# A change to a kernel

A Trainium2 kernel in raw Bass. Each change is traced through the code before it is run; then its result is given, and at the end why.

## The inputs

From the reference program:

~~~python
kernel_name = 'mk_hybrid_d2_jaxref_r8_256fc8'
~~~

The reference program's inputs, by name, type and shape:

~~~text
L0_attn_a_x: float32 [2, 1024, 128]
L0_attn_a_w_in: float32 [384, 128]
L0_attn_a_w_out: float32 [128, 128]
L0_attn_b_norm1_w: float32 [128]
L0_attn_b_norm2_w: float32 [128]
L0_attn_b_g_wq: float32 [128, 128]
L0_attn_b_g_kv_down: float32 [128, 32]
L0_attn_b_g_k_up: float32 [32, 32]
L0_attn_b_g_v_up: float32 [32, 32]
L0_attn_b_g_wo: float32 [128, 128]
L0_attn_b_l_wq: float32 [128, 128]
L0_attn_b_l_wk: float32 [128, 32]
L0_attn_b_l_wv: float32 [128, 32]
L0_attn_b_l_wo: float32 [128, 128]
L0_ffn_w_freq_real: float32 [128, 128]
L0_ffn_w_freq_imag: float32 [128, 128]
L0_ffn_bias: float32 [128]
L1_attn_a_W: float32 [128, 128]
L1_attn_a_b: float32 [128]
L1_attn_b_sf_w: float32 [128, 128]
L1_attn_b_sf_b: float32 [128]
L1_attn_b_mask: float32 [128, 128]
L1_attn_b_wq: float32 [128, 128]
L1_attn_b_bq: float32 [128]
L1_attn_b_wk: float32 [128, 128]
L1_attn_b_bk: float32 [128]
L1_attn_b_wv: float32 [128, 128]
L1_attn_b_bv: float32 [128]
L1_attn_b_wo: float32 [128, 128]
L1_attn_b_bo: float32 [128]
L1_attn_b_ff1_w: float32 [512, 128]
L1_attn_b_ff1_b: float32 [512]
L1_attn_b_ff2_w: float32 [128, 512]
L1_attn_b_ff2_b: float32 [128]
L1_attn_b_g1: float32 [128]
L1_attn_b_b1: float32 [128]
L1_attn_b_g2: float32 [128]
L1_attn_b_b2: float32 [128]
L1_attn_b_g3: float32 [128]
L1_attn_b_b3: float32 [128]
L1_ffn_input_ids: int32 [2, 64]
L1_ffn_gate_w: float32 [16, 128]
L1_ffn_gate_b: float32 [16]
L1_ffn_w13: float32 [16, 128, 128]
L1_ffn_w2: float32 [16, 128, 64]
L1_ffn_w13_s: float32 [128, 128]
L1_ffn_w2_s: float32 [128, 64]
~~~

## The kernel

This version passes the check below. Parts that the changes do not touch are left out, as marked.

~~~python
from contextlib import ExitStack
import numpy as np
import concourse.bass as bass
from concourse import mybir
F32 = mybir.dt.float32
BF16 = mybir.dt.bfloat16
BF16_NP = mybir.dt.np(BF16)
ALU = mybir.AluOpType
ACT = mybir.ActivationFunctionType
AX = mybir.AxisListType
B, S, E = 2, 1024, 128
T = B * S
CH = 512
NC = T // CH
CB = S // CH
P = 128
H, D = 16, E // 16
KVH = 4
G = 4
NG = H // G
KT = S // P
VW = 2 * D
ROWS = 9 * D
PAD = 64
SL = S + PAD
XROWS = 16
WIN_A, WIN_L = 64, 32
W_A, W_L = P + WIN_A, P + WIN_L
NEG = -1e30
SCALE = float(1.0 / np.sqrt(np.float32(D)))
NE, INTER, TOPK = 16, 64, 4
ROUTE = 2.5
NPAIR = NE // 2
FF = 4 * E
NORMS = 13
LANE = 20
AW, AG, AL, AR = 0, 1, 2, 3
GQA = (False, True, True, False)
ROPE = (False, True, True, False)
U_AW, U_F0, U_AG, U_AL, U_F1, U_LOC, U_M0, U_SF, U_AR, U_FF, U_M1 = range(11)
R_AW, R_AG, R_AL, R_LOC, R_AR = range(5)
RECIP_OF = {AW: R_AW, AG: R_AG, AL: R_AL, AR: R_AR}
WCOLS = [
# ... lines 44 to 51 left out
VCOLS = ["n1", "n2", "f_b", "loc_b", "sf_b", "r_bq", "r_bk", "r_bo", "ff1_b0", "ff1_b1", "ff1_b2", "ff1_b3",
         "ff2_b", "g1", "b1", "g2", "b2", "g3", "b3"]
CCOLS = [("dft_c", 128), ("dft_s", 128), ("dft_ns", 128), ("idft_c", 128), ("idft_ns", 128), ("ident", 128),
         ("center", 128), ("mean", 128), ("ones", 128), ("head_q", 128), ("head_k", 32), ("offdiag", 128),
         ("near", P * (2 * KT - 1))]
BCOLS = [("ident", 128), ("band_q", 2 * W_A), ("band_a", 2 * W_A), ("band_l", 2 * W_L), ("causal", 128),
         ("spread", NPAIR * 128)]
def columns(spec):
    at, out = 0, {}
    for name, n in spec:
        out[name] = (at, at + n)
        at += n
    return out, at
WAT, WN = columns(WCOLS)
CAT, CN = columns(CCOLS)
BAT, BN = columns(BCOLS)
VAT = {name: i for i, name in enumerate(VCOLS)}
def build(nc, xt, wp, vp, cp, bp, rope_q, rope_k, bias_q, bias_k, out):
    ctx = ExitStack()
    with ctx:
        def sb(name, shape, dt):
            return ctx.enter_context(nc.sbuf_tensor(name, shape, dt))
        def sem(name):
            return ctx.enter_context(nc.semaphore(name))
# ... lines 76 to 82 left out
        eps = sb("eps", [P, 2], F32)
        fm = sb("fm", [P, 128], F32)
        g_kv = sb("g_kv", [P, 96], F32)
        ropeq = sb("ropeq", [P, 2, S], F32)
        ropek = sb("ropek", [KVH * D, 2, S], F32)
# ... lines 88 to 101 left out
        wbf = work[:, 0:12 * CH].bitcast(BF16).rearrange("p (t b i s) -> p t b i s", t=2, b=B, i=3)
        qf = work[:, 12 * CH:14 * CH].rearrange("p (m s) -> p m s", m=2)
        rem = work[:, 14 * CH:16 * CH].rearrange("p (m s) -> p m s", m=2)
        rope_t = aux[:].rearrange("p (m k s) -> p m k s", m=2, k=3)
# ... lines 106 to 116 left out
        ps = ctx.enter_context(nc.psum_tensor("ps", [P, 8, CH], F32))
        def bank(i):
            return ps[:, i, :]
        def two(i):
            return ps[:, i:i + 2, :].rearrange("p a s -> p (a s)")
        def w_(name, rows=P):
            a, b = WAT[name]
            return wsb[0:rows, a:b]
        def c_(name, rows=P):
            a, b = CAT[name]
            return csb[0:rows, a:b]
        def b_(name):
            a, b = BAT[name]
            return bsb[:, a:b]
        def v_(name, rows=P):
            return vsb[0:rows, VAT[name]:VAT[name] + 1]
        def ch(t, c):
            return t[:, c * CH:(c + 1) * CH]
        scr_q = nc.dram_tensor("scr_q", (9, P, T), BF16, kind="Internal").ap()
        scr_k = nc.dram_tensor("scr_k", (9, P, T), BF16, kind="Internal").ap()
        scr_kg = nc.dram_tensor("scr_kg", (9, KVH * D, T), BF16, kind="Internal").ap()
        scr_o = nc.dram_tensor("scr_o", (NG, P, T), F32, kind="Internal").ap()
# ... lines 139 to 141 left out
        s_rope = sem("rope_loaded")
# ... lines 143 to 152 left out
        n_z = sem("norm_done")
# ... lines 154 to 156 left out
        p_mm = sem("proj_in_psum")
        p_t = sem("rope_products")
        p_rot = sem("rope_sum")
        p_sq = sem("head_squares")
        p_var = sem("head_variance")
        p_ln = sem("head_log")
        p_r = sem("head_factor")
        p_f = sem("proj_float")
        p_fn = sem("proj_normed")
        p_1 = sem("part_1")
        p_r1 = sem("rest_1")
        p_2 = sem("part_2")
        p_3 = sem("part_3")
        p_v = sem("values_in_psum")
        p_vf = sem("values_copied")
        s_scr = sem("parts_stored")
        s_ol = [sem(f"attention_out_loaded{b}") for b in range(B)]
        d_add = sem("denominator_guarded")
        d_ln = sem("denominator_log")
        d_0 = sem("reciprocal_guess")
        d_u = sem("reciprocal_product")
        d_v = sem("reciprocal_done")
# ... lines 179 to 205 left out
        A = []
# ... lines 207 to 238 left out
        N_OF = {AW: 0, AG: 3, AL: 4, AR: 10}
        def wait_source(eng, n, c):
            s, k = nrm(n)[5]
            eng.wait_ge(s, 16 * NC if k is None else 4 * k + c + 1)
        def outputs(u, c):
            return 4 * (u - (u > U_LOC)) + c + 1
        def pieces(step, g):
            if step < 4:
                return [(step, P * step, P * step, CH), (step, CH, CH, S)]
            if step == 4:
                return [(5, 5 * P, 0, 3 * P), (7, 7 * P, 3 * P, 4 * P), (4, 4 * P, CH, S)]
            return [(6, 6 * P, 2 * P * g, 2 * P * g + 2 * P)]
        STEPS = 6
        UNITS = 5 * G + 1
        @block.sync
        def _(sp):
# ... lines 255 to 259 left out
            half = WAT["g_wq"][0]
            sp.dma_start(wsb[:, 0:half], wp[:, 0:half]).then_inc(s_w, 16)
            sp.dma_start(wsb[:, half:WN], wp[:, half:WN]).then_inc(s_w, 16)
            def rope_load(i):
                sp.dma_start(ropeq[:], rope_q[i].rearrange("k p s -> p k s")).then_inc(s_rope, 16)
                sp.dma_start(ropek[:], rope_k[i].rearrange("k p s -> p k s")).then_inc(s_rope, 16)
            def store_parts(a):
                for b in range(B):
                    for t in range(2):
                        rows = KVH * D if t and GQA[a] else P
                        dst = scr_q if t == 0 else (scr_kg if GQA[a] else scr_k)
                        for i in range(3):
                            done = 8 * a + 2 * (CB * b + CB - 1) + t + 1
                            sp.wait_ge([p_1, p_2, p_3][i], done)
                            slots = dst[3 * i:3 * i + 3] if t == 0 else dst[i:9:3]
                            src = wbf[0:rows, t, b, i].unsqueeze(1).broadcast_to([rows, 3, S])
                            sp.dma_start(slots[:, :, b * S:(b + 1) * S].rearrange("r p s -> p r s"),
                                         src).then_inc(s_scr, 16)
                sp.wait_ge(s_scr, 16 * 12 * (a + 1))
            def load_stacks(a, g, b):
                q = A[a]
                src = scr_q.rearrange("r (d h) s -> (r d) h s", h=H)[:, bass.ds(G * g, G), b * S:(b + 1) * S]
                sp.dma_start(qst[0:ROWS, b], src).then_inc(q["stack"][b], 16)
                if GQA[a]:
                    src = scr_kg.rearrange("r (d h) s -> (r d) h s", h=KVH)[:, bass.ds(g, 1), b * S:(b + 1) * S]
                    sp.dma_start(kst[0:ROWS, b, 0:1, PAD:SL], src).then_inc(q["stack"][b], 16)
                else:
                    src = scr_k.rearrange("r (d h) s -> (r d) h s", h=H)[:, bass.ds(G * g, G), b * S:(b + 1) * S]
                    sp.dma_start(kst[0:ROWS, b, :, PAD:SL], src).then_inc(q["stack"][b], 16)
                if a == AW:
                    sp.dma_start(qst[ROWS:ROWS + XROWS, b], bias_q[:, bass.ds(G * g, G), :])\
                      .then_inc(q["stack"][b], 16)
                    sp.dma_start(kst[ROWS:ROWS + XROWS, b], bias_k[:, bass.ds(G * g, G), :])\
                      .then_inc(q["stack"][b], 16)
            def load_max(g, b):
                sp.wait_ge(w_n, 4 * (2 * g + b + 1))
                for i in range(3):
                    r = ROWS + XROWS - 3 + i
                    sp.dma_start(qst[r:r + 1, b].rearrange("p g s -> p (g s)"), mxp[:, b, i, :]).then_inc(w_l[b], 16)
            def store_out(a, g, b):
                q = A[a]
                sp.wait_ge(q["oev"][b], g + 2)
                sp.dma_start(scr_o[bass.ds(g, 1), :, b * S:(b + 1) * S].rearrange("g p s -> (g p) s"),
                             oev[:, b, :]).then_inc(q["st"][b], 16)
            def attention(a):
                q = A[a]
                store_parts(a)
                for b in range(B):
                    sp.sem_inc(q["st"][b], 16)
                if a == AW:
                    sp.wait_ge(s_set, 1)
                else:
                    sp.wait_ge(s_zero, a)
                for b in range(B):
                    load_stacks(a, 0, b)
                def body(g, last):
                    if a == AW:
                        load_max(g, 0)
                        load_max(g, 1)
                    for b in range(B):
                        store_out(a, g, b)
                        if not last:
                            if a in (AW, AL):
                                sp.wait_ge(q["unit"][1], 8 * g + 4 * b + 4)
                            else:
                                sp.wait_ge(q["unit"][2], 14 * g + 7 * b + 7)
                            load_stacks(a, g + 1, b)
                with sp.Fori(0, NG - 1) as g:
                    body(g, False)
                body(NG - 1, True)
                for b in range(B):
                    sp.wait_ge(q["st"][b], 16 * (NG + 1))
                    for k, t in enumerate((ot, dt_)):
                        src = scr_o.rearrange("g (q r) s -> (g q) r s", q=G)[:, k * D:(k + 1) * D, b * S:(b + 1) * S]
                        sp.dma_start(t[:, b * S:(b + 1) * S], src).then_inc(s_ol[b], 16)
            attention(AW)
            rope_load(0)
            attention(AG)
            sp.wait_ge(p_t, 8)
            rope_load(1)
            attention(AL)
            attention(AR)
            for c in range(NC):
                sp.wait_ge(s_res, 4 * U_M1 + c + 1)
                sp.dma_start(out[:, c * CH:(c + 1) * CH], ch(x, c)).then_inc(s_out, 16)
            sp.wait_ge(s_out, 16 * NC)
        @block.gpsimd
        def _(pool):
            def rest_of(a):
                for c in range(NC):
                    for t in range(2):
                        m = 2 * c + t
                        k = 8 * a + m
                        r = KVH * D if t and GQA[a] else P
                        rt_ = rope_t[0:r, m % 2]
                        if ROPE[a]:
                            kr = k - 8
                            pool.wait_ge(p_3, k)
                            pool.wait_ge(p_t, kr + 1)
                            nc.gpsimd.tensor_tensor(rt_[:, 0], rt_[:, 0], rt_[:, 1], ALU.add).then_inc(p_rot, 1)
                            pool.wait_ge(p_r, kr + 1)
                            nc.gpsimd.tensor_tensor(qf[0:r, m % 2], rt_[:, 0], rt_[:, 2], ALU.mult)\
                                .then_inc(p_fn, 1)
                        pool.wait_ge(p_1, k + 1)
                        part = wbf[0:r, t, c // CB, :, (c % CB) * CH:(c % CB + 1) * CH]
                        nc.gpsimd.tensor_tensor(rem[0:r, m % 2], qf[0:r, m % 2], part[:, 0], ALU.subtract)\
                            .then_inc(p_r1, 1)
                        pool.wait_ge(p_2, k + 1)
                        nc.gpsimd.tensor_tensor(part[:, 2], rem[0:r, m % 2], part[:, 1], ALU.subtract)\
                            .then_inc(p_3, 1)
            def group_values(a):
                q = A[a]
                pool.wait_ge(p_vf, 4 * (a + 1))
                pool.wait_ge(p_3, 8 * (a + 1))
                nvh, nh = (1, 1) if GQA[a] else (G, G)
                with pool.Fori(0, NG) as g:
                    for b in range(B):
                        pool.wait_ge(q["oev"][b], g + 1)
                        nc.gpsimd.tensor_copy(vg[:, b, :, 0:nh, :],
                                              vf[:, b * KT:(b + 1) * KT, bass.ds(nvh * g, nvh), :])\
                            .then_inc(q["vg"][b], 1)
            def reciprocal(i):
                for c in range(NC):
                    d = ch(dloc if i == R_LOC else dt_, c)
                    pool.wait_ge(d_0, 4 * i + c + 1)
                    nc.gpsimd.tensor_tensor(rcp[:, 1, c], d, rcp[:, 0, c], ALU.mult).then_inc(d_u, 1)
            def attention(a):
                if a != AW:
                    pool.wait_ge(s_res, 4 * {AG: U_AW, AL: U_AG, AR: U_M0}[a] + 4)
                    nc.gpsimd.memset(stf[64:P, :], 0.0).then_inc(s_zero, 1)
                    pool.wait_ge(s_zero, a)
                rest_of(a)
                group_values(a)
                reciprocal(RECIP_OF[a])
            pool.wait_ge(s_cst, 48)
            attention(AW)
            attention(AG)
            attention(AL)
            for v in range(B * KT):
                t = v % KT
                blk = work[:, (4 + v % 2) * S + t * P:(4 + v % 2) * S + (t + 1) * P]
                pool.wait_ge(l_e, v + 1)
                nc.gpsimd.tensor_tensor(blk, blk, c_("offdiag"), ALU.mult).then_inc(l_p, 1)
            reciprocal(R_LOC)
            attention(AR)
        @block.scalar
        def _(act):
            def norm(n):
                src, _, kind, _, _, _ = nrm(n)
                for c in range(NC):
                    i = 4 * n + c
                    if kind == "ln":
                        act.wait_ge(n_cen, i + 1 - 4 * (n > 3) - 4 * (n > 4))
                        nc.scalar.activation(nsq[:, c], bank(c), ACT.Square).then_inc(n_sq, 1)
                    else:
                        wait_source(act, n, c)
                        nc.scalar.activation(nsq[:, c], ch(src, c), ACT.Square).then_inc(n_sq, 1)
                e = eps[:, 0:1] if kind == "ln" else eps[:, 1:2]
                for c in range(NC):
                    i = 4 * n + c
                    act.wait_ge(n_var, i + 1)
                    nc.scalar.activation(nrr[:, c], bank(4 + c), ACT.Ln, bias=e).then_inc(n_ln, 1)
                    act.wait_ge(n_ln, i + 1)
                    nc.scalar.activation(nrr[:, c], nrr[:, c], ACT.Exp, scale=-0.5).then_inc(n_r, 1)
            def parts_of(a):
                for c in range(NC):
                    for t in range(2):
                        m = 2 * c + t
                        k = 8 * a + m
                        r = KVH * D if t and GQA[a] else P
                        if a == AW:
                            act.wait_ge(p_mm, k + 1)
                            if m >= 2:
                                act.wait_ge(p_r1, k - 1)
                            nc.scalar.activation(qf[:, m % 2], bank(c + 4 * t), ACT.Copy).then_inc(p_f, 1)
                            act.wait_ge(p_f, m + 1)
                        elif a == AR:
                            act.wait_ge(p_mm, k + 1)
                            if m >= 2:
                                act.wait_ge(p_r1, k - 1)
                            nc.scalar.activation(qf[:, m % 2], bank(c + 4 * t), ACT.Identity,
                                                 bias=v_("r_bk" if t else "r_bq")).then_inc(p_f, 1)
                            act.wait_ge(p_f, 8 + m + 1)
                        else:
                            kr = k - 8
                            rt_ = rope_t[0:r, m % 2]
                            act.wait_ge(p_rot, kr + 1)
                            nc.scalar.activation(rt_[:, 1], rt_[:, 0], ACT.Square).then_inc(p_sq, 1)
                            act.wait_ge(p_var, kr + 1)
                            nc.scalar.activation(rt_[:, 2], ps[0:r, c, :], ACT.Ln, bias=eps[0:r, 1:2])\
                                .then_inc(p_ln, 1)
                            act.wait_ge(p_ln, kr + 1)
                            nc.scalar.activation(rt_[:, 2], rt_[:, 2], ACT.Exp, scale=-0.5).then_inc(p_r, 1)
                            act.wait_ge(p_fn, kr + 1)
                        part = wbf[0:r, t, c // CB, :, (c % CB) * CH:(c % CB + 1) * CH]
                        nc.scalar.activation(part[:, 0], qf[0:r, m % 2], ACT.Copy).then_inc(p_1, 1)
                        act.wait_ge(p_r1, k + 1)
                        nc.scalar.activation(part[:, 1], rem[0:r, m % 2], ACT.Copy).then_inc(p_2, 1)
            def band_soft(a):
                q = A[a]
                w = W_A if a == AW else W_L
                for i in range(2):
                    act.sem_inc(q["soft"][i], 1)
                with act.Fori(0, NG) as g:
                    for b in range(B):
                        for st in range(2):
                            act.wait_ge(q["pv"][st], 2 * g + b + 1)
                            for g4 in range(G):
                                k = G * st + g4
                                act.wait_ge(q["unit"][k % 2], 8 * g + 4 * b + k // 2 + 1)
                                src = ps[:, 2 * (k % 2):2 * (k % 2) + 2, 0:2 * w]
                                dst = prob[:, st, g4].rearrange("p (a s) -> p a s", a=2)[:, :, 0:2 * w]
                                nc.scalar.activation(dst, src, ACT.Exp, scale=SCALE).then_inc(q["soft"][k % 2], 1)
            def full_soft(a):
                q = A[a]
                slots = (0, 2) if a == AR else (0, 1, 2)
                for i in slots:
                    act.sem_inc(q["soft"][i], 1)
                with act.Fori(0, NG) as g:
                    for b in range(B):
                        for st in range(STEPS):
                            act.wait_ge(q["pv"][st % 2], 6 * g + 3 * b + st // 2 + 1)
                            for g4 in range(G if st < 5 else 1):
                                k = G * st + g4
                                if k % 3 not in slots:
                                    continue
                                lo = P * st if st < 4 else 0
                                act.wait_ge(q["unit"][k % 3], 14 * g + 7 * b + k // 3 + 1)
                                nc.scalar.activation(prob[:, st % 2, g4, lo:S], two(2 * (k % 3))[:, lo:S],
                                                     ACT.Relu if a == AR else ACT.Exp, scale=SCALE)\
                                    .then_inc(q["soft"][k % 3], 1)
            def reciprocal(i):
                for c in range(NC):
# ... lines 493 to 499 left out
                    else:
                        act.wait_ge(s_ol[c // CB], 32 * (i + 1))
                    nc.scalar.activation(rcp[:, 2, c], d, ACT.Ln).then_inc(d_ln, 1)
                    act.wait_ge(d_ln, k + 1)
                    nc.scalar.activation(rcp[:, 0, c], rcp[:, 2, c], ACT.Exp, scale=-1.0).then_inc(d_0, 1)
            def moe_layer(i):
                act.wait_ge(m_log, i + 1)
                nc.scalar.activation(rt[:, 0:16 * NE], bank(7)[:, 0:16 * NE], ACT.Exp, scale=-1.0)\
                    .then_inc(m_e, 1)
                for c in range(NC):
                    for j in range(NPAIR + 1):
                        k = (i * NC + c) * (NPAIR + 1) + j
                        r = P if j < NPAIR else INTER
                        act.wait_ge(m_gu, k + 1)
                        if k >= 2:
                            act.wait_ge(m_su, k - 1)
                        nc.scalar.activation(moe[0:r, 0, k % 2], ps[0:r, k % 2, :], ACT.Silu).then_inc(m_sg, 1)
            LOG_EXP = "natural_log_exp_and_others"
            nc.scalar.preload_act_table_set(LOG_EXP)
# ... lines 519 to 539 left out
            for v in range(B * KT):
# ... lines 541 to 547 left out
                nc.scalar.activation(work[:, (4 + v % 2) * S:(5 + v % 2) * S],
                                     work[:, (2 + v % 2) * S:(3 + v % 2) * S], ACT.Exp).then_inc(l_e, 1)
            nc.scalar.preload_act_table_set(LOG_EXP)
            reciprocal(R_LOC)
# ... lines 552 to 561 left out
            for c in range(NC):
                for j in range(FF // P):
# ... lines 564 to 567 left out
                    nc.scalar.activation(ffh[:, c % 2, j], bank(j), ACT.Relu,
                                         bias=v_(f"ff1_b{j}")).then_inc(f_r, 1)
            norm(12)
            moe_layer(1)
        @block.vector
        def _(dve):
            nc.vector.memzero(stf[:]).then_inc(s_set, 1)
            nc.vector.memset(eps[:, 0:1], 1e-5).then_inc(s_set, 1)
            nc.vector.memset(eps[:, 1:2], 1e-6).then_inc(s_set, 1)
            nc.vector.memset(vf[:, :, :, D:VW], 1.0).then_inc(s_set, 1)
            nc.vector.memzero(ps[:, 6:8, :]).then_inc(s_set, 1)
            def norm(n):
                src, dst, kind, g, b, _ = nrm(n)
                for c in range(NC):
                    i = 4 * n + c
                    dve.wait_ge(n_r, i + 1)
                    if kind == "rms":
                        nc.vector.scalar_tensor_tensor(out=ch(dst, c), in0=ch(src, c), scalar=v_(g), in1=nrr[:, c],
                                                       op0=ALU.mult, op1=ALU.mult).then_inc(n_z, 1)
                    elif g is None:
                        nc.vector.tensor_tensor(ch(dst, c), bank(c), nrr[:, c], ALU.mult).then_inc(n_z, 1)
                    else:
                        nc.vector.scalar_tensor_tensor(out=ch(dst, c), in0=bank(c), scalar=v_(g), in1=nrr[:, c],
                                                       op0=ALU.mult, op1=ALU.mult).then_inc(n_half, 1)
                        dve.wait_ge(n_half, 4 * (n - 9) + c + 1)
                        nc.vector.tensor_scalar(ch(dst, c), ch(dst, c), v_(b), None, ALU.add).then_inc(n_z, 1)
            def residual(u, dst, c, bias=None, src=None):
                dve.wait_ge(s_lin, outputs(u, c))
                last = u in (U_AL, U_FF)
# ... lines 597 to 603 left out
                    return
                ins.then_inc(s_mid, 1)
                dve.wait_ge(s_mid, (4 if u == U_FF else 0) + c + 1)
                nc.vector.tensor_tensor(ch(x, c), ch(x, c), ch(h, c), ALU.add).then_inc(s_res, 1)
            def project(a):
                nvh = KVH if GQA[a] else H
                for c in range(NC):
                    if ROPE[a]:
                        for t in range(2):
                            m = 2 * c + t
                            kr = 8 * a + m - 8
                            r = KVH * D if t else P
                            tab = ropek if t else ropeq
                            cols = slice((c % CB) * CH, (c % CB + 1) * CH)
                            rt_ = rope_t[0:r, m % 2]
                            dve.wait_ge(p_mm, 8 * a + m + 1)
                            if m == 0:
                                dve.wait_ge(s_rope, 32 * a)
                            if m >= 2:
                                dve.wait_ge(p_fn, kr - 1)
                            nc.vector.tensor_tensor(rt_[:, 0], ps[0:r, c, :], tab[:, 0, cols], ALU.mult)
                            nc.vector.tensor_tensor(rt_[:, 1], ps[0:r, 4 + c, :], tab[:, 1, cols], ALU.mult)\
                                .then_inc(p_t, 1)
                    dve.wait_ge(p_v, 4 * a + c + 1)
                    dst = vf[:, 4 * c:4 * c + 4, 0:nvh, 0:D]
                    src = bank(c)[:, 0:4 * nvh * D].rearrange("p (t h d) -> p t h d", t=4, d=D)
                    if a == AR:
                        bv = w_("r_bv").rearrange("p (h d) -> p h d", d=D)
                        for tt in range(4):
                            ins = nc.vector.tensor_tensor(dst[:, tt], src[:, tt], bv, ALU.add)
                    else:
                        ins = nc.vector.tensor_copy(dst, src)
                    ins.then_inc(p_vf, 1)
            def copy_out(a, g, b):
                q = A[a]
                dve.wait_ge(q["pv"][1], (2 * g + b + 2) if a in (AW, AL) else (6 * g + 3 * b + 4))
                dve.wait_ge(q["st"][b], 16 * g + 16)
                nc.vector.tensor_copy(oev[:, b, :], two(6)).then_inc(q["oev"][b], 1)
            def attention_loop(a):
                q = A[a]
# ... lines 644 to 650 left out
                with dve.Fori(0, NG) as g:
# ... lines 652 to 673 left out
                    for b in range(B):
# ... lines 675 to 686 left out
                        copy_out(a, g, b)
            def attention_end(a, u, dst, bias=None):
                i = RECIP_OF[a]
                for c in range(NC):
                    if a == AR:
                        dve.wait_ge(s_ol[c // CB], 32 * 4)
                        nc.vector.tensor_scalar(ch(dt_, c), ch(dt_, c), 1e-9, None, ALU.add).then_inc(d_add, 1)
                for c in range(NC):
                    k = 4 * i + c
                    dve.wait_ge(d_u, k + 1)
                    nc.vector.scalar_tensor_tensor(out=rcp[:, 2, c], in0=rcp[:, 1, c], scalar=-2.0,
                                                   in1=rcp[:, 0, c], op0=ALU.add, op1=ALU.mult).then_inc(d_v, 1)
                    dve.wait_ge(d_v, k + 1)
                    nc.vector.scalar_tensor_tensor(out=ch(ot, c), in0=ch(ot, c), scalar=-1.0,
# ... lines 701 to 713 left out
                def done(ins):
                    step[0] += 1
                    ins.then_inc(m_d, 1)
                def after():
                    dve.wait_ge(m_d, step[0])
# ... lines 719 to 824 left out
            for v in range(B * KT + 1):
# ... lines 826 to 833 left out
                if v:
# ... lines 835 to 841 left out
                    else:
                        dve.wait_ge(l_acc, u)
                        nc.vector.tensor_tensor(acc, acc, wt, ALU.add).then_inc(l_acc, 1)
            for c in range(NC):
                dve.wait_ge(l_den, c + 1)
                nc.vector.tensor_scalar(ch(dloc, c), bank(c), 1e-7, None, ALU.add).then_inc(d_add, 1)
            for c in range(NC):
                k = 4 * R_LOC + c
                dve.wait_ge(d_u, k + 1)
                nc.vector.scalar_tensor_tensor(out=rcp[:, 2, c], in0=rcp[:, 1, c], scalar=-2.0,
                                               in1=rcp[:, 0, c], op0=ALU.add, op1=ALU.mult).then_inc(d_v, 1)
                dve.wait_ge(d_v, k + 1)
                dve.wait_ge(l_pv, B * KT)
                nc.vector.scalar_tensor_tensor(out=rcp[:, 2, c], in0=bank(4 + c), scalar=-1.0,
                                               in1=rcp[:, 2, c], op0=ALU.mult, op1=ALU.mult).then_inc(d_o, 1)
                dve.wait_ge(d_o, k + 1)
                nc.vector.tensor_tensor(ch(x, c), ch(x, c), rcp[:, 2, c], ALU.add).then_inc(s_res, 1)
            norm(7)
            moe_layer(0)
# ... lines 861 to 874 left out
        def _(pe):
            def mm(o, l, r, start=True, stop=True):
                return nc.tensor.matmul(o, l, r, start=start, stop=stop, skip_group_check=True)
            def norm(n):
                src, _, kind, _, _, _ = nrm(n)
                if kind == "ln":
                    for c in range(NC):
                        wait_source(pe, n, c)
                        mm(bank(c), c_("center"), ch(src, c)).then_inc(n_cen, 1)
                for c in range(NC):
                    pe.wait_ge(n_sq, 4 * n + c + 1)
                    mm(bank(4 + c), c_("mean"), nsq[:, c]).then_inc(n_var, 1)
            def project(a):
                n = N_OF[a]
                if a == AW:
                    wq, wk, wv = [(w_("a_wq"),)], [(w_("a_wk"),)], w_("a_wv")
                if a == AR:
                    wq, wk, wv = [(w_("r_wq"),)], [(w_("r_wk"),)], w_("r_wv")
                if a == AG:
                    wq, wk, wv = [(w_("g_wq"), w_("g_wqr"))], [(g_kv[:, 0:32], g_kv[:, 32:64])], g_kv[:, 64:96]
                if a == AL:
                    wq, wk, wv = [(w_("l_wq"), w_("l_wqr"))], [(w_("l_wk"), w_("l_wkr"))], w_("l_wv")
                r_v = KVH * D if GQA[a] else P
                for c in range(NC):
                    pe.wait_ge(n_z, 4 * n + c + 1)
                    for t in range(2):
                        m = 2 * c + t
                        k = 8 * a + m
                        ws = (wk if t else wq)[0]
                        if ROPE[a]:
                            r = KVH * D if t else P
                            kr = k - 8
                            if t:
                                pe.wait_ge(p_r, kr)
                            mm(ps[0:r, c, :], ws[0], ch(z, c))
                            mm(ps[0:r, 4 + c, :], ws[1], ch(z, c)).then_inc(p_mm, 1)
                            pe.wait_ge(p_sq, kr + 1)
                            rt_ = rope_t[0:r, m % 2]
                            mm(ps[0:r, c, :], c_("head_k", r) if t else c_("head_q"), rt_[:, 1]).then_inc(p_var, 1)
                        else:
                            mm(bank(c + 4 * t), ws[0], ch(z, c)).then_inc(p_mm, 1)
                    if ROPE[a]:
                        pe.wait_ge(p_r, 8 * a - 8 + 2 * c + 2)
                    else:
                        pe.wait_ge(p_f, (8 if a == AR else 0) + 2 * c + 1)
                    for tt in range(4):
                        ins = mm(bank(c)[:, tt * r_v:(tt + 1) * r_v],
                                 z[:, (4 * c + tt) * P:(4 * c + tt + 1) * P], wv)
                    ins.then_inc(p_v, 1)
            def start_loop(a):
                q = A[a]
                for s in q["pv"]:
                    pe.sem_inc(s, 1)
                pe.wait_ge(p_vf, 4 * (a + 1))
                pe.wait_ge(p_2, 8 * (a + 1))
            def band_loop(a):
                q = A[a]
# ... lines 932 to 934 left out
                def maxima(g, b):
# ... lines 936 to 946 left out
                    pe.wait_ge(w_m[1], 16 * g + 8 * b + 8 + 1)
                    nc.tensor.transpose(bank(4)[0:G * KT, 0:P], mxq[:, b, :], c_("ident")).then_inc(w_t, 1)
                def scores(g, b, st):
                    for g4 in range(G):
# ... lines 951 to 1035 left out
            def attention_end(a, u, wo):
                i = RECIP_OF[a]
                for c in range(NC):
                    pe.wait_ge(d_o, 4 * i + c + 1)
                    mm(bank(4 + c), w_(wo), ch(ot, c)).then_inc(s_lin, 1)
            def linear(u, n, lhs):
                for c in range(NC):
                    pe.wait_ge(n_z, 4 * n + c + 1)
                    mm(bank(4 + c), lhs, ch(z, c)).then_inc(s_lin, 1)
# ... lines 1045 to 1071 left out
                def down(c, j):
                    k = (i * NC + c) * (NPAIR + 1) + j
                    r = P if j < NPAIR else INTER
                    if j < NPAIR:
                        pe.wait_ge(m_h, (i * NC + c) * NPAIR + j + 1)
                    else:
                        pe.wait_ge(m_su, k + 1)
                    return mm(bank(4 + c), w_("w_down", r)[:, j * P:j * P + P], moe[0:r, 2, k % 2], j == 0, j == NPAIR)
# ... lines 1080 to 1176 left out
def bf16_parts(v):
    out, rest = [], v.astype(np.float32)
    for _ in range(3):
        part = rest.astype(BF16_NP)
        out.append(part)
        rest = rest - part.astype(np.float32)
    return out
def float_constants():
    c = np.zeros((P, CN), np.float32)
    def put(name, v):
        a, b = CAT[name]
        c[0:v.shape[0], a:b] = v
# ... lines 1189 to 1207 left out
def bfloat_constants():
    c = np.zeros((P, BN), np.float32)
    def put(name, v):
        a, b = BAT[name]
        c[0:v.shape[0], a:b] = v
# ... lines 1213 to 1216 left out
    put("band_q", np.tile(np.where(ok, 0.0, NEG), (1, 2)))
    ok = (w - i >= 0) & (w - i <= WIN_A)
    put("band_a", np.tile(np.where(ok, 0.0, NEG), (1, 2)))
    w = np.arange(W_L)[None, :]
    ok = (w - i >= 0) & (w - i < WIN_L)
    put("band_l", np.tile(np.where(ok, 0.0, NEG), (1, 2)))
# ... lines 1223 to 1225 left out
        for part in range(3):
# ... lines 1227 to 1260 left out
def kernel(**inputs):
# ... lines 1262 to 1269 left out
    def put(name, a):
        lo, hi = WAT[name]
        w[0:a.shape[0], lo:hi] = a
# ... lines 1273 to 1327 left out
    args = [nc.dram_tensor(n, a.shape, mybir.dt.from_np(a.dtype), kind="ExternalInput").ap()
            for n, a in arrays.items()]
    args.append(nc.dram_tensor("out_x", (E, T), F32, kind="ExternalOutput").ap())
# ... lines 1331 to 1334 left out
~~~

## The check

Each version is built for the chip and then run in the instruction-level simulator with its race detector on. The run must end, and the outputs must be finite and agree with the reference within bounds. A version can fail by a data race, a semaphore race, a deadlock, NaN or inf, wrong values, a read of memory that it has not written, or a refusal by the build. The simulator fills memory that was never written with NaN and refuses most reads of bytes that still belong to an earlier tile.

## Change 1, to the kernel above

~~~diff
--- before.py
+++ after.py
@@ -169,7 +169,7 @@
         p_3 = sem("part_3")
         p_v = sem("values_in_psum")
         p_vf = sem("values_copied")
-        s_scr = sem("parts_stored")
+        s_scr = [sem(f"parts_stored{b}") for b in range(B)]
         s_ol = [sem(f"attention_out_loaded{b}") for b in range(B)]
         d_add = sem("denominator_guarded")
         d_ln = sem("denominator_log")
@@ -263,19 +263,18 @@
             def rope_load(i):
                 sp.dma_start(ropeq[:], rope_q[i].rearrange("k p s -> p k s")).then_inc(s_rope, 16)
                 sp.dma_start(ropek[:], rope_k[i].rearrange("k p s -> p k s")).then_inc(s_rope, 16)
-            def store_parts(a):
-                for b in range(B):
-                    for t in range(2):
-                        rows = KVH * D if t and GQA[a] else P
-                        dst = scr_q if t == 0 else (scr_kg if GQA[a] else scr_k)
-                        for i in range(3):
-                            done = 8 * a + 2 * (CB * b + CB - 1) + t + 1
-                            sp.wait_ge([p_1, p_2, p_3][i], done)
-                            slots = dst[3 * i:3 * i + 3] if t == 0 else dst[i:9:3]
-                            src = wbf[0:rows, t, b, i].unsqueeze(1).broadcast_to([rows, 3, S])
-                            sp.dma_start(slots[:, :, b * S:(b + 1) * S].rearrange("r p s -> p r s"),
-                                         src).then_inc(s_scr, 16)
-                sp.wait_ge(s_scr, 16 * 12 * (a + 1))
+            def store_parts(a, b):
+                for t in range(2):
+                    rows = KVH * D if t and GQA[a] else P
+                    dst = scr_q if t == 0 else (scr_kg if GQA[a] else scr_k)
+                    for i in range(3):
+                        done = 8 * a + 2 * (CB * b + CB - 1) + t + 1
+                        sp.wait_ge([p_1, p_2, p_3][i], done)
+                        slots = dst[3 * i:3 * i + 3] if t == 0 else dst[i:9:3]
+                        src = wbf[0:rows, t, b, i].unsqueeze(1).broadcast_to([rows, 3, S])
+                        sp.dma_start(slots[:, :, b * S:(b + 1) * S].rearrange("r p s -> p r s"),
+                                     src).then_inc(s_scr[b], 16)
+                sp.wait_ge(s_scr[b], 16 * 6 * (a + 1))
             def load_stacks(a, g, b):
                 q = A[a]
                 src = scr_q.rearrange("r (d h) s -> (r d) h s", h=H)[:, bass.ds(G * g, G), b * S:(b + 1) * S]
@@ -303,7 +302,6 @@
                              oev[:, b, :]).then_inc(q["st"][b], 16)
             def attention(a):
                 q = A[a]
-                store_parts(a)
                 for b in range(B):
                     sp.sem_inc(q["st"][b], 16)
                 if a == AW:
@@ -311,6 +309,7 @@
                 else:
                     sp.wait_ge(s_zero, a)
                 for b in range(B):
+                    store_parts(a, b)
                     load_stacks(a, 0, b)
                 def body(g, last):
                     if a == AW:
@@ -346,27 +345,25 @@
         @block.gpsimd
         def _(pool):
             def rest_of(a):
-                for c in range(NC):
-                    for t in range(2):
-                        m = 2 * c + t
-                        k = 8 * a + m
-                        r = KVH * D if t and GQA[a] else P
-                        rt_ = rope_t[0:r, m % 2]
-                        if ROPE[a]:
-                            kr = k - 8
-                            pool.wait_ge(p_3, k)
-                            pool.wait_ge(p_t, kr + 1)
-                            nc.gpsimd.tensor_tensor(rt_[:, 0], rt_[:, 0], rt_[:, 1], ALU.add).then_inc(p_rot, 1)
-                            pool.wait_ge(p_r, kr + 1)
-                            nc.gpsimd.tensor_tensor(qf[0:r, m % 2], rt_[:, 0], rt_[:, 2], ALU.mult)\
-                                .then_inc(p_fn, 1)
-                        pool.wait_ge(p_1, k + 1)
-                        part = wbf[0:r, t, c // CB, :, (c % CB) * CH:(c % CB + 1) * CH]
-                        nc.gpsimd.tensor_tensor(rem[0:r, m % 2], qf[0:r, m % 2], part[:, 0], ALU.subtract)\
-                            .then_inc(p_r1, 1)
-                        pool.wait_ge(p_2, k + 1)
-                        nc.gpsimd.tensor_tensor(part[:, 2], rem[0:r, m % 2], part[:, 1], ALU.subtract)\
-                            .then_inc(p_3, 1)
+                def third(m):
+                    k = 8 * a + m
+                    c, t = m // 2, m % 2
+                    r = KVH * D if t and GQA[a] else P
+                    pool.wait_ge(p_2, k + 1)
+                    part = wbf[0:r, t, c // CB, :, (c % CB) * CH:(c % CB + 1) * CH]
+                    nc.gpsimd.tensor_tensor(part[:, 2], rem[0:r, t], part[:, 1], ALU.subtract).then_inc(p_3, 1)
+                for m in range(2 * NC + 1):
+                    if ROPE[a] and m < 2 * NC:
+                        k, kr, t = 8 * a + m, 8 * a + m - 8, m % 2
+                        r = KVH * D if t else P
+                        pool.wait_ge(p_r, kr + 1)
+                        if m >= 2:
+                            pool.wait_ge(p_1, k - 1)
+                            pool.wait_ge(p_r1, k - 1)
+                        nc.gpsimd.tensor_tensor(qf[0:r, t], rope_t[0:r, t, 0], rope_t[0:r, t, 2], ALU.mult)\
+                            .then_inc(p_fn, 1)
+                    if m:
+                        third(m - 1)
             def group_values(a):
                 q = A[a]
                 pool.wait_ge(p_vf, 4 * (a + 1))
@@ -422,42 +419,58 @@
                     act.wait_ge(n_ln, i + 1)
                     nc.scalar.activation(nrr[:, c], nrr[:, c], ACT.Exp, scale=-0.5).then_inc(n_r, 1)
             def parts_of(a):
-                for c in range(NC):
-                    for t in range(2):
-                        m = 2 * c + t
-                        k = 8 * a + m
-                        r = KVH * D if t and GQA[a] else P
-                        if a == AW:
-                            act.wait_ge(p_mm, k + 1)
-                            if m >= 2:
-                                act.wait_ge(p_r1, k - 1)
-                            nc.scalar.activation(qf[:, m % 2], bank(c + 4 * t), ACT.Copy).then_inc(p_f, 1)
-                            act.wait_ge(p_f, m + 1)
-                        elif a == AR:
-                            act.wait_ge(p_mm, k + 1)
-                            if m >= 2:
-                                act.wait_ge(p_r1, k - 1)
-                            nc.scalar.activation(qf[:, m % 2], bank(c + 4 * t), ACT.Identity,
-                                                 bias=v_("r_bk" if t else "r_bq")).then_inc(p_f, 1)
-                            act.wait_ge(p_f, 8 + m + 1)
-                        else:
-                            kr = k - 8
-                            rt_ = rope_t[0:r, m % 2]
-                            act.wait_ge(p_rot, kr + 1)
-                            nc.scalar.activation(rt_[:, 1], rt_[:, 0], ACT.Square).then_inc(p_sq, 1)
-                            act.wait_ge(p_var, kr + 1)
-                            nc.scalar.activation(rt_[:, 2], ps[0:r, c, :], ACT.Ln, bias=eps[0:r, 1:2])\
-                                .then_inc(p_ln, 1)
-                            act.wait_ge(p_ln, kr + 1)
-                            nc.scalar.activation(rt_[:, 2], rt_[:, 2], ACT.Exp, scale=-0.5).then_inc(p_r, 1)
-                            act.wait_ge(p_fn, kr + 1)
-                        part = wbf[0:r, t, c // CB, :, (c % CB) * CH:(c % CB + 1) * CH]
-                        nc.scalar.activation(part[:, 0], qf[0:r, m % 2], ACT.Copy).then_inc(p_1, 1)
-                        act.wait_ge(p_r1, k + 1)
-                        nc.scalar.activation(part[:, 1], rem[0:r, m % 2], ACT.Copy).then_inc(p_2, 1)
+                def part(m, n):
+                    c, t = m // 2, m % 2
+                    r = KVH * D if t and GQA[a] else P
+                    return wbf[0:r, t, c // CB, n, (c % CB) * CH:(c % CB + 1) * CH]
+                def first(m):
+                    k, c, t = 8 * a + m, m // 2, m % 2
+                    r = KVH * D if t and GQA[a] else P
+                    if ROPE[a]:
+                        act.wait_ge(p_fn, k - 8 + 1)
+                        nc.scalar.activation(part(m, 0), qf[0:r, t], ACT.Copy).then_inc(p_1, 1)
+                        return
+                    act.wait_ge(p_mm, k + 1)
+                    if a == AR:
+                        nc.scalar.activation(part(m, 0), bank(c + 4 * t), ACT.Identity,
+                                             bias=v_("r_bk" if t else "r_bq")).then_inc(p_1, 1)
+                    else:
+                        nc.scalar.activation(part(m, 0), bank(c + 4 * t), ACT.Copy).then_inc(p_1, 1)
+                def second(m):
+                    t = m % 2
+                    r = KVH * D if t and GQA[a] else P
+                    act.wait_ge(p_r1, 8 * a + m + 1)
+                    nc.scalar.activation(part(m, 1), rem[0:r, t], ACT.Copy).then_inc(p_2, 1)
+                for m in range(2 * NC + 1):
+                    if not ROPE[a]:
+                        if m < 2 * NC:
+                            first(m)
+                        if m:
+                            second(m - 1)
+                        continue
+                    kr, t = 8 * a + m - 8, m % 2
+                    r = KVH * D if t else P
+                    if m < 2 * NC:
+                        rt_ = rope_t[0:r, t]
+                        act.wait_ge(p_rot, kr + 1)
+                        nc.scalar.activation(rt_[:, 1], rt_[:, 0], ACT.Square).then_inc(p_sq, 1)
+                    if m:
+                        first(m - 1)
+                    if m < 2 * NC:
+                        act.wait_ge(p_var, kr + 1)
+                        nc.scalar.activation(rt_[:, 2], ps[0:r, 2 * (m % 3), :], ACT.Ln, bias=eps[0:r, 1:2])\
+                            .then_inc(p_ln, 1)
+                        act.wait_ge(p_ln, kr + 1)
+                        nc.scalar.activation(rt_[:, 2], rt_[:, 2], ACT.Exp, scale=-0.5).then_inc(p_r, 1)
+                    if m:
+                        second(m - 1)
+            def parts_are_stored(a):
+                for b in range(B):
+                    act.wait_ge(s_scr[b], 16 * 6 * (a + 1))
             def band_soft(a):
                 q = A[a]
                 w = W_A if a == AW else W_L
+                parts_are_stored(a)
                 for i in range(2):
                     act.sem_inc(q["soft"][i], 1)
                 with act.Fori(0, NG) as g:
@@ -473,6 +486,7 @@
             def full_soft(a):
                 q = A[a]
                 slots = (0, 2) if a == AR else (0, 1, 2)
+                parts_are_stored(a)
                 for i in slots:
                     act.sem_inc(q["soft"][i], 1)
                 with act.Fori(0, NG) as g:
@@ -607,26 +621,47 @@
                 nc.vector.tensor_tensor(ch(x, c), ch(x, c), ch(h, c), ALU.add).then_inc(s_res, 1)
             def project(a):
                 nvh = KVH if GQA[a] else H
-                for c in range(NC):
-                    if ROPE[a]:
-                        for t in range(2):
-                            m = 2 * c + t
-                            kr = 8 * a + m - 8
-                            r = KVH * D if t else P
-                            tab = ropek if t else ropeq
-                            cols = slice((c % CB) * CH, (c % CB + 1) * CH)
-                            rt_ = rope_t[0:r, m % 2]
-                            dve.wait_ge(p_mm, 8 * a + m + 1)
-                            if m == 0:
-                                dve.wait_ge(s_rope, 32 * a)
-                            if m >= 2:
-                                dve.wait_ge(p_fn, kr - 1)
-                            nc.vector.tensor_tensor(rt_[:, 0], ps[0:r, c, :], tab[:, 0, cols], ALU.mult)
-                            nc.vector.tensor_tensor(rt_[:, 1], ps[0:r, 4 + c, :], tab[:, 1, cols], ALU.mult)\
-                                .then_inc(p_t, 1)
+                def rotary(m):
+                    k, kr, c, t = 8 * a + m, 8 * a + m - 8, m // 2, m % 2
+                    r = KVH * D if t else P
+                    tab = ropek if t else ropeq
+                    cols = slice((c % CB) * CH, (c % CB + 1) * CH)
+                    rt_ = rope_t[0:r, t]
+                    dve.wait_ge(p_mm, k + 1)
+                    if m == 0:
+                        dve.wait_ge(s_rope, 32 * a)
+                    if m >= 2:
+                        dve.wait_ge(p_fn, kr - 1)
+                    nc.vector.tensor_tensor(rt_[:, 0], ps[0:r, 2 * (m % 3), :], tab[:, 0, cols], ALU.mult)
+                    nc.vector.tensor_tensor(rt_[:, 1], ps[0:r, 2 * (m % 3) + 1, :], tab[:, 1, cols], ALU.mult)\
+                        .then_inc(p_t, 1)
+                    dve.wait_ge(p_t, kr + 1)
+                    nc.vector.tensor_tensor(rt_[:, 0], rt_[:, 0], rt_[:, 1], ALU.add).then_inc(p_rot, 1)
+                def float_copy(m):
+                    c, t = m // 2, m % 2
+                    dve.wait_ge(p_mm, 8 * a + m + 1)
+                    if a == AR:
+                        ins = nc.vector.tensor_scalar(qf[:, t], bank(c + 4 * t), v_("r_bk" if t else "r_bq"), None,
+                                                      ALU.add)
+                    else:
+                        ins = nc.vector.tensor_copy(qf[:, t], bank(c + 4 * t))
+                    ins.then_inc(p_f, 1)
+                def rest(m):
+                    k, c, t = 8 * a + m, m // 2, m % 2
+                    r = KVH * D if t and GQA[a] else P
+                    if not ROPE[a]:
+                        dve.wait_ge(p_f, (8 if a == AR else 0) + m + 1)
+                    dve.wait_ge(p_1, k + 1)
+                    if m >= 2:
+                        dve.wait_ge(p_2, k - 1)
+                        dve.wait_ge(p_3, k - 1)
+                    part = wbf[0:r, t, c // CB, 0, (c % CB) * CH:(c % CB + 1) * CH]
+                    nc.vector.tensor_tensor(rem[0:r, t], qf[0:r, t], part, ALU.subtract).then_inc(p_r1, 1)
+                def copy_values(c):
                     dve.wait_ge(p_v, 4 * a + c + 1)
                     dst = vf[:, 4 * c:4 * c + 4, 0:nvh, 0:D]
-                    src = bank(c)[:, 0:4 * nvh * D].rearrange("p (t h d) -> p t h d", t=4, d=D)
+                    src = bank(6 + c % 2 if ROPE[a] else c)[:, 0:4 * nvh * D]\
+                        .rearrange("p (t h d) -> p t h d", t=4, d=D)
                     if a == AR:
                         bv = w_("r_bv").rearrange("p (h d) -> p h d", d=D)
                         for tt in range(4):
@@ -634,6 +669,13 @@
                     else:
                         ins = nc.vector.tensor_copy(dst, src)
                     ins.then_inc(p_vf, 1)
+                for m in range(2 * NC + 1):
+                    if m < 2 * NC:
+                        rotary(m) if ROPE[a] else float_copy(m)
+                    if m:
+                        rest(m - 1)
+                    if m and m % 2 == 0:
+                        copy_values(m // 2 - 1)
             def copy_out(a, g, b):
                 q = A[a]
                 dve.wait_ge(q["pv"][1], (2 * g + b + 2) if a in (AW, AL) else (6 * g + 3 * b + 4))
@@ -895,32 +937,42 @@
                 if a == AL:
                     wq, wk, wv = [(w_("l_wq"), w_("l_wqr"))], [(w_("l_wk"), w_("l_wkr"))], w_("l_wv")
                 r_v = KVH * D if GQA[a] else P
-                for c in range(NC):
-                    pe.wait_ge(n_z, 4 * n + c + 1)
-                    for t in range(2):
-                        m = 2 * c + t
-                        k = 8 * a + m
+                def values_by_token(c):
+                    if ROPE[a]:
+                        if c < 2:
+                            pe.wait_ge(n_z, 4 * n + 3 + c)
+                        else:
+                            pe.wait_ge(p_vf, 4 * a + c - 1)
+                    else:
+                        pe.wait_ge(p_f, (8 if a == AR else 0) + 2 * c + 1)
+                        pe.wait_ge(p_1, 8 * a + 2 * c + 1)
+                    for tt in range(4):
+                        ins = mm(bank(6 + c % 2 if ROPE[a] else c)[:, tt * r_v:(tt + 1) * r_v],
+                                 z[:, (4 * c + tt) * P:(4 * c + tt + 1) * P], wv)
+                    ins.then_inc(p_v, 1)
+                for m in range(2 * NC + 1):
+                    c, t = m // 2, m % 2
+                    kr = 8 * a + m - 8
+                    if m < 2 * NC:
+                        if t == 0:
+                            pe.wait_ge(n_z, 4 * n + c + 1)
                         ws = (wk if t else wq)[0]
                         if ROPE[a]:
                             r = KVH * D if t else P
-                            kr = k - 8
-                            if t:
-                                pe.wait_ge(p_r, kr)
-                            mm(ps[0:r, c, :], ws[0], ch(z, c))
-                            mm(ps[0:r, 4 + c, :], ws[1], ch(z, c)).then_inc(p_mm, 1)
-                            pe.wait_ge(p_sq, kr + 1)
-                            rt_ = rope_t[0:r, m % 2]
-                            mm(ps[0:r, c, :], c_("head_k", r) if t else c_("head_q"), rt_[:, 1]).then_inc(p_var, 1)
+                            if m >= 3:
+                                pe.wait_ge(p_ln, kr - 2)
+                            mm(ps[0:r, 2 * (m % 3), :], ws[0], ch(z, c))
+                            mm(ps[0:r, 2 * (m % 3) + 1, :], ws[1], ch(z, c)).then_inc(p_mm, 1)
                         else:
                             mm(bank(c + 4 * t), ws[0], ch(z, c)).then_inc(p_mm, 1)
-                    if ROPE[a]:
-                        pe.wait_ge(p_r, 8 * a - 8 + 2 * c + 2)
-                    else:
-                        pe.wait_ge(p_f, (8 if a == AR else 0) + 2 * c + 1)
-                    for tt in range(4):
-                        ins = mm(bank(c)[:, tt * r_v:(tt + 1) * r_v],
-                                 z[:, (4 * c + tt) * P:(4 * c + tt + 1) * P], wv)
-                    ins.then_inc(p_v, 1)
+                    if m and t == 0:
+                        values_by_token(c - 1)
+                    if m and ROPE[a]:
+                        u, tu = m - 1, (m - 1) % 2
+                        r = KVH * D if tu else P
+                        pe.wait_ge(p_sq, kr)
+                        mm(ps[0:r, 2 * (u % 3), :], c_("head_k", r) if tu else c_("head_q"), rope_t[0:r, tu, 1])\
+                            .then_inc(p_var, 1)
             def start_loop(a):
                 q = A[a]
                 for s in q["pv"]:
~~~

### Trace

1. Hunks in order.
   - `s_scr` becomes a list of two semaphores. `store_parts(a, b)` stores one batch and waits for 96(a+1). Stacks of batch 0 load before batch 1 is stored.
   - Pool keeps the `qf` product (`p_fn`) and the third part (`p_3`).
   - ACT writes part 0 straight from PSUM outside ROPE and runs one trip skewed. `parts_are_stored` is added before both soft loops.
   - DVE takes over the rotary add (`p_rot`), the float copy (`p_f`) and the remainder (`p_r1`).
   - PE uses banks 2(m%3) and 2(m%3)+1 for ROPE, values go to banks 6+c%2, and the variance matmul is one trip late.

2. Store counts. Each batch issues 2*3 = 6 DMAs of 16, so 96 for a=0 and 384 for a=3. That matches `16 * 6 * (a + 1)`. `done` for b=0, t=1, a=0 is 2*1+2 = 4, m=3 finished; for b=1 it is 8. Every wait is for the full total of its own semaphore, as the Trainium skill's page on DMA requires. The next layer cannot add to it before ACT's wait is over, since it needs ACT's parts.

3. Can stacks of batch 0 land on bytes still in use? DRAM columns 0:S and S:2S are disjoint. The layout of `stf` and `qst` is left out. The zeroing of `stf` in Pool follows only `s_res`, so it already ran beside norm and rotary. What an unseen alias would do is not guessed. Batch 0's stores require the new projection to have started, so PE has left the earlier loop that read the stacks.

4. Batch 0's stacks can load while batch 1 is being stored. PE's `start_loop` waits for `p_vf` 4(a+1) and `p_2` 8(a+1), so PSUM readers of the projection are finished. ACT's `prob` writes, which may share `work`, follow both `s_scr` waits; those imply all of `p_3`, hence the last reads of `qf`, `rem` and `wbf`. `group_values` keeps its own `p_3` wait. The inner lines of `attention_loop` are left out.

5. ROPE PSUM, AG, n=3. ACT's norm subtracts 4 for n>3 and again for n>4 from `n_cen`, so norms 3 and 4 are the ones without centering, and banks 0 to 3 are free of norm readers. m=0 writes banks 0,1 and m=1 banks 2,3 after `n_z` 4n+1. m=2 writes banks 4,5 after `n_z` 4n+2, which implies the Ln reads of banks 4 and 5. m=3 returns to banks 0,1 after `p_ln` kr-2 = 1: Ln of m=0 is done, and the rotary reads came before it. m=7 reuses banks 2,3 after Ln of m=4, count 5. These close.

6. Values. c=0 waits for `n_z` 4n+3, the norm's read of bank 6; c=1 for 4n+4, bank 7. c=2 waits for `p_vf` 4a+1 (copy of c=0), c=3 for 4a+2. Columns are 4*32 = 128, inside a bank. The variance at trip m, for u=m-1, waits for `p_sq` kr, exactly the Square of u; it overwrites bank 2(u%3), whose DVE reads precede `p_rot`.

7. `rope_t`. Rotary m=2 waits for `p_fn` kr-1 = 1, product of m=0. That follows Exp, Ln, variance matmul and Square, so all three fields are free. The in-place add waits for its own `p_t` kr+1; the first product has no increment, but the skill gives VectorE strict FIFO, with the pipe emptied behind each op. Square writes field 1 after `p_rot`. The table reload still waits for `p_t` 8, after both table reads of m=7.

8. `qf` and `rem`. In ROPE, Pool at m=2 waits for `p_1` and `p_r1` k-1, both readers of m=0. Outside ROPE, DVE itself reads `qf[t]` in `rest(m-2)` and then writes it in `float_copy(m)`; no wait orders the two, and strict FIFO with equal-length streams is only assumed to keep the order. `rest(2)` waits for `p_2` and `p_3` at 8a+1, both readers of `rem[0]`. Its own read of `qf` waits for `p_f` m+1, or 8+m+1 for AR, matching eight increments per non-ROPE layer. The ROPE read gets the Pool write through `p_1`. Third reads DVE's `rem` through `p_r1`, ACT and `p_2`.

9. Does the ROPE skew close a cycle? Trip 0: PE mm(0), DVE rotary(0), ACT Square(0). PE mm(1) has no PSUM wait, then variance(0), ACT Ln/Exp(0), Pool product(0). Trip 1: DVE rotary(1), ACT Square(1), first(0), DVE rest(0), PE mm(2), values(0), variance(1), ACT Ln(1), second(0), Pool product(1), third(0). Middle trip 4: mm(4) needs Ln(1), done; rotary(4) needs product(2), made from ACT trip 2; rest(3) needs part 1 and part 2 of m=1. Last, m=8: values(3) needs `p_vf` of c=1, variance(7) needs Square(7), first(7), rest(7), second(7), third(7) follow. No cycle.

10. Outside ROPE: PE mm(m) waits only for `n_z`. values(0) at m=2 waits for `p_f` and `p_1` of m=0, given at trip 0. DVE copies values(0) after rest(1). At m=8, m=7 is complete. Bank c is overwritten after both its readers, so the additional `p_1` wait covers the new ACT read.

11. Those two readers: `first(m)` on ACT and `float_copy(m)` on DVE both wait only for `p_mm` k+1 and both read `bank(c + 4 * t)`. Can they overlap? Yes, at m=0 and every later m. The Trainium skill's PSUM page counts ACT-read with DVE-read of one bank and quadrant as a collision on silicon. Nothing orders the pair. As memory accesses, however, read against read changes no bytes; whether the simulator's detector reports it is not shown by any printed line. This one stays open as a chip hazard.

12. Operands. Rotary has one PSUM input and one SBUF; `tensor_scalar` uses one PSUM tensor and a pointer scalar; Pool touches SBUF only. Bias addition on ACT and DVE may round apart, but the remainder is taken from `qf` minus the stored part, so the sum is kept.

13. Weighing: counts, banks and order hold in every printed line. The riskiest access is the paired read of step 11; its PSUM overwrite is closed by `pe.wait_ge(p_1, 8 * a + 2 * c + 1)`, though the pair itself is unordered. The early stack load is next, closed by `parts_are_stored(a)`. The forecast is a pass, with a bank-conflict report the main alternative.

Verdict before the run: it passes the check (chance of passing: 72 in 100).

### Result

The version failed with a data race.

~~~text
PsumBankConflict: PSUM bank conflict (core 0): DVE READ(ps) and the earlier Activation READ(ps) both use PSUM bank 0, partitions 0-31, and nothing orders them: the earlier instruction is Activation instruction #13 and engine DVE is only synchronized with Activation instructions through #12.
Prior Instruction I-831 : ACT Activation wait:S[proj_in_psum]>=1 out=[dt.bfloat16@work_set:[[16384, 128], [1, 512]]] in=[dt.float32@ps_set:[[4096, 128], [1, 512]], 0, 1, 0] func=ActivationFunctionType.Copy  update:S[part_1]++1
Current Instruction I-2230 : DVE TensorCopy wait:S[proj_in_psum]>=1 out=[dt.float32@work_set+6144:[[8192, 128], [1, 512]]] in=[dt.float32@ps_set:[[4096, 128], [1, 512]]]  update:S[proj_float]++1
~~~

## Trying a fix

Step 11 found this fault: the message's ACT read is `first(0)` of AW, Activation #13, and its DVE read is the TensorCopy of `float_copy(0)`, both on bank 0 behind `proj_in_psum` >= 1, with DVE synchronized only through #12. The repair tried here orders the two reads of every pair.

~~~diff
--- before.py
+++ after.py
@@ -641,4 +641,5 @@
                     c, t = m // 2, m % 2
                     dve.wait_ge(p_mm, 8 * a + m + 1)
+                    dve.wait_ge(p_1, 8 * a + m + 1)
                     if a == AR:
                         ins = nc.vector.tensor_scalar(qf[:, t], bank(c + 4 * t), v_("r_bk" if t else "r_bq"), None,
~~~

`part_1` reaches 8a+m+1 when `first(m)` has read the bank, so the DVE copy follows for AW and AR alike. No cycle arises: ACT issues `first(m)` before `second(m-1)`, whose `p_r1` comes from `rest(m-1)` after `float_copy(m)`. The wait also puts the write of `qf` behind `rest(m-2)`. The remaining risk is a second fault in the ROPE banks or an alias in left-out lines, such as early stack loads; the counts shown favour a pass. Chance of passing: 80 in 100.

The patched version passed the check.

The run confirms that ordering DVE's copy behind `first(m)` clears the report, and no second fault showed; the patched version was not run on a chip. The patch cures the fault and keeps ACT's direct PSUM read. It gives up the overlap of the two bank reads. The reverse order, `first(m)` waiting for `p_f` outside ROPE, would also order the two reads. That was not run.

## Why change 1 failed

The deciding rule comes from both the message and the Trainium skill's PSUM page: two engines on one bank and quadrant must be ordered, reads against reads included. Before the change ACT was the only reader of these projection results, and PE reused bank c for the values only after `p_f`.

A chip would be exposed to harm wherever the two reads overlap: that page measured ScalarE-read with VectorE-read as a `PSUM_COLLISION`, with mostly wrong data for the readers.

The trace in hindsight. Step 11 found the exact pair and said that nothing orders it, then discounted it: "read against read changes no bytes". The PSUM page says that colliding readers mostly get wrong data, and the run shows that the simulator reports such an unordered pair. Two waits for one `p_mm` count before reads of one `bank(c + 4 * t)` were enough to forecast a failure.

Step 13 rightly said that `pe.wait_ge(p_1, 8 * a + 2 * c + 1)` closes only PE's overwrite and that the pair is unordered. Its claim that "order" holds "in every printed line" contradicts that, and the forecast of a pass rested on it.

Step 8 took DVE's rewrite of `qf[t]` after its own read to be kept in order by strict FIFO and stream lengths. The patched version closes it by semaphores: the new wait needs `first(m)`, which ACT issues after `second(m-2)`, and that waited for the `p_r1` of `rest(m-2)`. Whether FIFO order alone would have passed was not run.

Step 7 rightly named the wait for `p_t`. The emptied pipe that it added would not be enough alone: the Trainium skill's page on VectorE warns that the drain does not make a same-engine read after write safe. What closes the add is `dve.wait_ge(p_t, kr + 1)`, on the later, in-order second product; the patched version keeps it.

To carry over. When a change lets a second engine read a PSUM bank directly, check that semaphore waits, direct or through a chain, order it against every other engine's access to that bank and quadrant; two waits on the producer's count do not order them, and two reads of one bank and quadrant already conflict.
